# A change to a kernel

A Trainium2 kernel in raw Bass. Each change is traced through the code before it is run; then its result is given, and at the end why.

## The inputs

The reference program's inputs, by name, type and shape:

~~~text
x: float32 [64, 64, 1024]
itok_B_78_3631: int32 [64]
L0_cond_log_dt: float32 [64]
L0_cond_C: float32 [64, 64, 2]
L0_cond_log_A_real: float32 [64, 64]
L0_cond_A_imag: float32 [64, 64]
L0_cond_D: float32 [64]
L0_ffn_w_gate: float32 [2752, 1024]
L0_ffn_w_up: float32 [2752, 1024]
L0_ffn_w_down: float32 [1024, 2752]
~~~

## The kernel

This version passes the check below. Parts that the changes do not touch are left out, as marked.

~~~python
import math
from contextlib import ExitStack
import concourse.bass as bass
from concourse import mybir
ALU = mybir.AluOpType
ACT = mybir.ActivationFunctionType
F32 = mybir.dt.float32
F32R = mybir.dt.float32r
BF16 = mybir.dt.bfloat16
I32 = mybir.dt.int32
X = mybir.AxisListType.X
P = 128
QMAX = 127.0
S_MIN = 1e-8
ROUND = 1.5 * 2.0**23
TURN_RAD = 6.283185
def split_dims(x_shape, gate_shape):
    B, H, L = x_shape
    F = gate_shape[0]
    return dict(
        B=B, H=H, L=L, F=F,
        C=L // P,
        TILES=B * H // P,
        FC=-(-F // P),
        KROW=L + P,
    )
def unit_slot(d, par, u):
    start = par * (2 * d["F"] - 2 * d["L"]) + u * d["L"]
    return slice(start, start + d["L"])
def reduce_turns(dve, tick, phase, angle, turns, bound):
# ... lines 31 to 34 left out
    tick(dve.tensor_scalar(turns, angle, 1.0 / (2 * math.pi), ROUND, ALU.mult, ALU.add))
    tick(dve.tensor_scalar(turns, turns, ROUND, None, ALU.subtract))
# ... lines 37 to 43 left out
def load_rows(sp, x, x_bufs, x_loaded, i, par, B):
    for hh in range(2):
        sp.dma_start(x_bufs[par][hh * B:(hh + 1) * B, :],
                     x[:, bass.ds(2 * i + hh, 1), :].squeeze(1)).then_inc(x_loaded[par], 16)
def long_filters(nc, ctx, d, banks, log_dt, C, log_A_real, A_imag, D, lengths, k_rev, ident, ones, identb, rounder, mask, scratch,
                 x, w_gate, w_up, w_f32, toep, x_bufs, t_loaded, x_loaded, w_loaded):
    H, B, L, NC = d["H"], d["B"], d["L"], d["C"]
    N = log_A_real.shape[1]
    H2 = H // 2
    R = 32
# ... lines 54 to 64 left out
    def sem(name):
        return ctx.enter_context(nc.semaphore(name))
# ... lines 67 to 81 left out
    last_one = sb([1, R])
# ... lines 83 to 89 left out
    ps_cols = banks[7][:, 0:4 * H2].rearrange("p (k h) -> p k h", k=4)
    HB = 512 // R
    ps_k = [banks[b][0:R, :].rearrange("p (a r) -> p a r", a=HB) for b in (6, 5, 4, 3)]
# ... lines 93 to 109 left out
    halves = [slice(0, HB), slice(HB, 2 * HB)]
    assert H2 == 2 * HB
    powers = power[:].unsqueeze(2).to_broadcast([P, 2, H2, R])
    def over(k):
        return cols[:, k, :].unsqueeze(2).to_broadcast([P, H2, R])
# ... lines 115 to 120 left out
    def on_sync(sp):
# ... lines 122 to 126 left out
        sp.dma_start(len_i[:], lengths.rearrange("(a b) -> a b", a=1).to_broadcast([P, B])).then_inc(len_loaded, 16)
        for i in range(2):
            load_rows(sp, x, x_bufs, x_loaded, i, i, B)
        for i in range(2):
            for g, w in enumerate((w_gate, w_up)):
                sp.dma_start(w_f32[:, unit_slot(d, i, g)], w[i * P:(i + 1) * P, :]).then_inc(w_loaded[2 * i + g], 16)
# ... lines 133 to 146 left out
    def on_vector(dve):
# ... lines 148 to 153 left out
        tick(dve.tensor_scalar(e_n[:], logs[:], 1.0 / ln2, ROUND, ALU.mult, ALU.add))
        tick(dve.tensor_scalar(e_n[:], e_n[:], ROUND, None, ALU.subtract))
# ... lines 156 to 168 left out
        for hp in range(2):
            half = slice(hp * N, hp * N + N)
# ... lines 171 to 181 left out
        tick(dve.tensor_tensor(mask[:], len_f[:].unsqueeze(1).to_broadcast([P, NC, B]),
                               place_f[:].unsqueeze(2).to_broadcast([P, NC, B]), ALU.is_gt))
# ... lines 184 to 213 left out
        for half, hs in enumerate(halves):
            for kind in range(2):
                tick(dve.tensor_tensor(phase[:, kind, hs], over(1)[:, hs], powers[:, kind, hs], ALU.mult))
            tick(dve.tensor_scalar(turns[:, :, hs], phase[:, :, hs], ROUND, ROUND, ALU.add, ALU.subtract))
            tick(dve.tensor_tensor(phase[:, :, hs], phase[:, :, hs], turns[:, :, hs], ALU.subtract))
            reached["phase", half] = count[0]
        for half, hs in enumerate(halves):
# ... lines 221 to 223 left out
            tick(dve.scalar_tensor_tensor(out=co, in0=co, scalar=0.5, in1=de, op0=ALU.subtract, op1=ALU.mult))
# ... lines 225 to 230 left out
            tick(dve.tensor_tensor(high_re[:, hs], t1, t0, ALU.subtract))
# ... lines 232 to 235 left out
    def on_gpsimd(pool):
        pool.memset(ident[:], 0.0).then_inc(const_step, 1)
        pool.memset(last_one[:], 0.0).then_inc(const_step, 1)
# ... lines 239 to 241 left out
        pool.memset(rounder[:], ROUND)
# ... lines 243 to 248 left out
        pool.affine_select(out=last_one[:], in_=last_one[:], compare_op=ALU.not_equal, fill=1.0,
                           base=-(R - 1), pattern=[[1, R]], channel_multiplier=0).then_inc(const_step, 1)
        pool.wait_ge(const_step, 3)
        pool.tensor_copy(identb[:], ident[:]).then_inc(consts_ready, 1)
# ... lines 253 to 262 left out
        pool.tensor_tensor(s(W_IM), s(W_IM), s(C1), ALU.subtract).then_inc(pool_small, 1)
    def on_scalar(act):
# ... lines 265 to 271 left out
        for half, hs in enumerate(halves):
# ... lines 273 to 278 left out
    def copy_filters(act, half):
        for b in (2 * half, 2 * half + 1):
# ... lines 281 to 283 left out
            act.activation(k_sb[:, b % 2, first:first + HB, :], ps_k[b][:], ACT.Copy).then_inc(k_copied, 1)
    def on_tensor(pe):
        pe.wait_ge(consts_ready, 1)
        pe.wait_ge(dve_step, reached["small"])
        for k, src in enumerate((A, FRAC, CT_RE, CT_IM)):
            last = pe.transpose(ps_cols[:, k, :], s(src), ident[0:H2, 0:H2])
        last.then_inc(cols_done, 1)
        for b in range(len(ps_k)):
            hp, first = b % 2, b // 2 * HB
            pe.matmul(ps_k[b][:], last_one[:], d_rows[0:1, hp, first:first + HB, :], start=True, stop=False,
                      skip_group_check=True).then_inc(d_added, 1)
        make_filters(pe, 0)
    def make_filters(pe, half):
# ... lines 297 to 299 left out
        last = [None, None]
        for j in range(HB):
            for hp in range(2):
                rows = slice(N * hp, N * hp + N)
                pe.matmul(ps_k[2 * half + hp][:, j, :], high_re[rows, first + j, :], cosine[rows, 1, first + j, :],
                          start=False, stop=False, skip_group_check=True)
            for hp in range(2):
                rows = slice(N * hp, N * hp + N)
                last[hp] = pe.matmul(ps_k[2 * half + hp][:, j, :], high_im[rows, first + j, :],
                                     sine[rows, 1, first + j, :], start=False, stop=True, skip_group_check=True)
        for hp in range(2):
            last[hp].then_inc(k_done, 1)
    return dict(sync=on_sync, vector=on_vector, gpsimd=on_gpsimd, scalar=on_scalar, tensor=on_tensor,
                copy_filters=copy_filters, make_filters=make_filters, k_copied=k_copied, k_stored=k_stored)
def convolve_and_pack(nc, ctx, d, banks, filters, x, w_gate, w_up, w_down, k_rev, xq_dram, s_dram, ident, ones, identb, rounder, mask,
                      wgu, wd, sx_all, w_f32, toep, u, tail, x_bufs, t_loaded, x_loaded, w_loaded):
    B, H, L, F, NC, TILES, FC, KROW = (d[k] for k in ("B", "H", "L", "F", "C", "TILES", "FC", "KROW"))
    GU_ITERS = FC
    DOWN_TILES = L // P
    DOWN_FIRST = GU_ITERS + 1
    WEIGHT_ITERS = DOWN_FIRST + DOWN_TILES
    GU_UNITS = 2 * GU_ITERS
    BATCHES = -(-FC // NC)
    assert WEIGHT_ITERS <= TILES and BATCHES == 3 and F % 64 == 0 and FC % 2 == 0
    def sb(name, shape, dt=F32):
        return ctx.enter_context(nc.sbuf_tensor(name, shape, dt))
    def sem(name):
        return ctx.enter_context(nc.semaphore(name))
    w_int = sb("w_int", [P, FC * P], BF16)
    w_inv = sb("w_inv", [P, 2, 2])
    w_max = sb("w_max", [P, 2])
    w_s = sb("w_s", [P, 2])
    s_cols = sb("s_cols", [P, GU_UNITS + DOWN_TILES])
    s_rows = sb("s_rows", [GU_UNITS + DOWN_TILES, P])
    y = tail[:, 0:2 * L].rearrange("p (k c h b) -> p k c h b", k=2, c=NC, h=2)
    xq = tail[:, 2 * L:2 * L + L // 2].bitcast(BF16).rearrange("p (c t) -> p c t", c=NC)
    y_max, diag = tail[:, 5 * L // 2:5 * L // 2 + P], tail[:, 5 * L // 2 + P:5 * L // 2 + 2 * P]
    t_max = sb("t_max", [P, 1])
    t_s = sb("t_s", [P, 1])
    t_inv = sb("t_inv", [P, 1])
    ps_x = banks[0:2]
    ps_y = [b[:].rearrange("p (c b) -> p c b", c=NC) for b in banks[2:4]]
    ps_w = [b[:].bitcast(BF16).rearrange("p (c t) -> p c t", c=NC) for b in banks[4:6]]
    ps_m, ps_i = (b[:, 0:P] for b in banks[6:8])
    k_copied, k_stored = filters["k_copied"], filters["k_stored"]
    down_loaded = [sem(f"down_loaded{j}") for j in range(2)]
    x_turned = sem("x_turned")
    u_done = sem("u_done")
    conv_done = sem("conv_done")
    y_masked = sem("y_masked")
    y_max_done = sem("y_max_done")
    max_turned = sem("max_turned")
    scale_step = sem("scale_step")
    diag_ready = sem("diag_ready")
    inv_spread = sem("inv_spread")
# ... lines 355 to 361 stand in the diff
    w_int_ready = sem("w_int_ready")
    w_turned = sem("w_turned")
    w_placed = sem("w_placed")
    s_turned = sem("s_turned")
    s_copied = sem("s_copied")
    s_stored = sem("s_stored")
    def row_of(i):
        return min(P * i, F - P) if isinstance(i, int) else P * i
    stage = ["gu"]
    def gate_stage(i):
        return i < GU_ITERS if isinstance(i, int) else stage[0] == "gu"
    def has(i, end):
        return not isinstance(i, int) or i < end
    def slot(par, u):
        return unit_slot(d, par, u)
    def down_slot(par):
        return (par + DOWN_FIRST) % 2
    def down_half(par):
        return slice(down_slot(par) * F, (down_slot(par) + 1) * F)
    def down_stage(i):
        return DOWN_FIRST <= i < WEIGHT_ITERS if isinstance(i, int) else stage[0] == "down"
    def weight_turn(i):
        return i if gate_stage(i) else i - (DOWN_FIRST - GU_ITERS)
    def down_cols(k):
        return slice(k * L, min(F, (k + 1) * L))
    def turn_cols(k):
        return slice(k * L, min(FC * P, (k + 1) * L))
    def pieces(i, k):
        return 2 * i + k if gate_stage(i) else BATCHES * i + (GU_UNITS - BATCHES * DOWN_FIRST) + k
    def run(eng, body, between=lambda: None):
        body(0, 0)
        body(1, 1)
        stage[0] = "gu"
        with eng.Fori(2, GU_ITERS - 5, 2) as i:
            body(i, 0)
            body(i + 1, 1)
        for i in range(GU_ITERS - 4, DOWN_FIRST):
            body(i, i % 2)
        between()
        stage[0] = "down"
        with eng.Fori(DOWN_FIRST, WEIGHT_ITERS - 3, 2) as i:
            body(i, DOWN_FIRST % 2)
            body(i + 1, 1 - DOWN_FIRST % 2)
        for i in range(WEIGHT_ITERS - 2, TILES):
            body(i, i % 2)
    def on_sync(sp):
        def load_t(i, par, hh):
            load_toeplitz(sp, k_rev, toep, t_loaded, i, par, hh, L, KROW)
        def load_x(i, par):
            load_rows(sp, x, x_bufs, x_loaded, i, par, B)
        def load_gu(i, par, u):
            sp.dma_start(w_f32[:, slot(par, u)], (w_gate, w_up)[u][bass.ds(row_of(i), P), :]).then_inc(
                w_loaded[2 * par + u], 16)
        def load_down(i, par):
            sp.dma_start(w_f32[:, down_half(par)],
                         w_down[bass.ds((i - DOWN_FIRST) * P, P), :]).then_inc(down_loaded[down_slot(par)], 16)
        def body(i, par):
            if gate_stage(i):
# ... lines 420 to 433 stand in the diff
            if isinstance(i, int) and GU_ITERS - 2 <= i < GU_ITERS:
# ... lines 435 to 451 stand in the diff
            if has(i, TILES - 2):
                sp.wait_ge(conv_done, 2 * i + 2)
                load_t(i + 2, par, 1)
            if isinstance(i, int) and i == TILES - 1:
                store_xq(i)
        def store_xq(i):
            sp.wait_ge(xq_ready, i + 1)
            sp.dma_start(xq_dram[bass.ds(i, 1), :, :].squeeze(0), xq[:].rearrange("p c t -> p (c t)")).then_inc(xq_stored, 16)
        def store_scales(part):
            sp.wait_ge(s_copied, part + 1)
            full = FC - 1
            if part == 0:
                for g in range(2):
                    sp.dma_start(s_dram[g, 0:full * P].rearrange("(t p) -> t p", p=P),
                                 s_rows[g * FC:g * FC + full, :]).then_inc(s_stored, 16)
                    sp.dma_start(s_dram[g, full * P:F].rearrange("(a p) -> a p", a=1),
                                 s_rows[g * FC + full:(g + 1) * FC, P - (F - full * P):P]).then_inc(s_stored, 16)
                sp.wait_ge(s_stored, 64)
            else:
                sp.dma_start(s_dram[2, 0:L].rearrange("(t p) -> t p", p=P),
                             s_rows[0:DOWN_TILES, :]).then_inc(s_stored, 16)
# ... lines 473 to 479 stand in the diff
                pool.wait_ge(w_rounded, 2 * i + k + 1)
                src, out = w_f32[:, slot(par, k)][:, ::-1], w_int[:, k * L:(k + 1) * L]
            else:
                pool.wait_ge(w_rounded, i + GU_UNITS - DOWN_FIRST + 1)
                cols = down_cols(k)
                src, out = w_f32[:, down_half(par)][:, cols], w_int[:, cols]
            if turned is not None:
                pool.wait_ge(w_turned, turned)
            if not gate_stage(i) and k == BATCHES - 1:
                pool.tensor_tensor(w_int[:, F:FC * P], w_f32[:, down_half(par)][:, F - (FC * P - F):F],
                                   rounder[:].to_broadcast([P, FC * P - F]), ALU.subtract)
            pool.tensor_tensor(out, src, rounder[:].to_broadcast([P, out.shape[1]]),
                               ALU.subtract).then_inc(w_int_ready, 1)
        unround(0, 0, 0, None)
        def body(i, par):
            if gate_stage(i):
                unround(i, par, 1, pieces(i, 1) - 1 if not isinstance(i, int) or i >= 1 else None)
            elif down_stage(i):
                unround(i, par, 2, pieces(i, 0))
            if not gate_stage(i) and has(i, WEIGHT_ITERS - 1):
                unround(i + 1, 1 - par, 0, pieces(i, 0) + 1 if down_stage(i) else GU_UNITS)
            if gate_stage(i) and has(i, GU_ITERS - 1):
                unround(i + 1, 1 - par, 0, pieces(i, 0) + 1)
            if not gate_stage(i) and has(i, WEIGHT_ITERS - 1):
                unround(i + 1, 1 - par, 1, pieces(i, 1) + 1 if down_stage(i) else GU_UNITS)
        run(pool, body)
    def on_scalar(act):
        def take_u(i, par, k):
            half = slice(k * NC // 2, (k + 1) * NC // 2)
            act.wait_ge(x_turned, 2 * i + k + 1)
            if not isinstance(i, int) or i >= 2:
                act.wait_ge(conv_done, 2 * i - 2)
            act.activation(u[:, par, :, half, :], ps_x[k][:].rearrange("p (c h b) -> p h c b", h=2, b=B),
                           ACT.Copy).then_inc(u_done, 1)
        def round_gu(i, par, u):
            act.wait_ge(w_inv_ready, i + 1)
            cols = slot(par, u)
            act.activation(w_f32[:, cols], w_f32[:, cols], ACT.Copy, scale=w_inv[:, par, u:u + 1],
                           bias=ROUND).then_inc(w_rounded, 1)
        def round_down(i, par):
            act.wait_ge(w_inv_ready, weight_turn(i) + 1)
            cols = down_half(par)
            act.activation(w_f32[:, cols], w_f32[:, cols], ACT.Copy, scale=w_inv[:, par, 0:1],
                           bias=ROUND).then_inc(w_rounded, 1)
        def place_w(i, par, k):
            if isinstance(i, int) and i == 0 and k == 0:
                act.wait_ge(k_stored, 80)
            act.wait_ge(w_turned, pieces(i, k) + 1)
            if gate_stage(i):
                dst = wgu[:, :, bass.ds(row_of(i) + k * F, P)]
                act.activation(dst, ps_w[k][:], ACT.Copy).then_inc(w_placed, 1)
                return
            bank = ps_w[(BATCHES * down_slot(par) + k) % 2]
            cols = bass.ds((i - DOWN_FIRST) * P, P)
            whole = min(NC, FC - NC * k)
            act.activation(wd[:, NC * k:NC * k + whole, cols], bank[:, 0:whole, :], ACT.Copy).then_inc(w_placed, 1)
# ... lines 536 to 540 left out
        def body(i, par):
            if gate_stage(i):
                if not isinstance(i, int) or i >= 1:
                    place_w(i - 1, 1 - par, 1)
            elif isinstance(i, int) and i == GU_ITERS:
                place_w(i - 1, 1 - par, 1)
            if has(i, TILES - 1):
                take_u(i + 1, 1 - par, 0)
                take_u(i + 1, 1 - par, 1)
            if gate_stage(i):
                if has(i, GU_ITERS - 1):
                    round_gu(i + 1, 1 - par, 0)
            elif down_stage(i):
                place_w(i, par, 0)
                place_w(i, par, 1)
            if not gate_stage(i) and has(i, WEIGHT_ITERS - 1):
# ... lines 557 to 559 left out
            if gate_stage(i):
                if has(i, GU_ITERS - 1):
                    round_gu(i + 1, 1 - par, 1)
            elif down_stage(i):
                place_w(i, par, 2)
            if isinstance(i, int) and i == GU_ITERS:
                act.wait_ge(s_turned, 1)
                act.activation(s_rows[0:GU_UNITS, :], ps_m[0:GU_UNITS, :], ACT.Copy).then_inc(s_copied, 1)
            if isinstance(i, int) and i == WEIGHT_ITERS - 1:
                act.wait_ge(s_stored, 64)
                act.wait_ge(s_turned, 2)
                act.activation(s_rows[0:DOWN_TILES, :], ps_m[0:DOWN_TILES, :], ACT.Copy).then_inc(s_copied, 1)
        run(act, body)
    def on_vector(dve):
        def first_max(i, par):
            dve.wait_ge(w_loaded[2 * par], 8 * i - 8 * par + 16)
            dve.tensor_reduce(w_max[:, 0:1], w_f32[:, slot(par, 0)], X, ALU.max, apply_absolute_value=True)
        def scale_w(i, par):
            n = 2 if gate_stage(i) else 1
            if gate_stage(i):
                dve.wait_ge(w_loaded[2 * par + 1], 8 * i - 8 * par + 16)
                ins = dve.tensor_reduce(w_max[:, 1:2], w_f32[:, slot(par, 1)], X, ALU.max,
                                        apply_absolute_value=True)
            else:
                q = down_slot(par)
                dve.wait_ge(down_loaded[q], 8 * (i - DOWN_FIRST) - 8 * q + 16)
                ins = dve.tensor_reduce(w_max[:, 0:1], w_f32[:, down_half(par)], X, ALU.max,
# ... lines 587 to 592 left out
            if not isinstance(i, int) or i >= 2:
                if gate_stage(i):
                    rounded = 2 * i - 2
                else:
                    rounded = GU_UNITS if isinstance(i, int) and i < DOWN_FIRST + 2 else i + GU_UNITS - DOWN_FIRST - 1
                dve.wait_ge(w_rounded, rounded)
            dve.reciprocal(w_inv[:, par, 0:n], w_s[:, 0:n]).then_inc(w_inv_ready, 1)
            if gate_stage(i):
                kept = s_cols[:, 0:GU_UNITS].rearrange("p (u t) -> p t u", u=2)[:, bass.ds(i, 1), :].squeeze(1)
# ... lines 602 to 605 left out
        def mask_y(i, par, hh):
            if hh == 0 and (not isinstance(i, int) or i >= 2):
                dve.wait_ge(xq_ready, i - 1)
            dve.wait_ge(conv_done, 2 * i + hh + 1)
            dve.tensor_tensor(y[:, par, :, hh, :], ps_y[hh][:], mask[:], ALU.mult).then_inc(y_masked, 1)
# ... lines 611 to 620 left out
        def max_y(i, par):
            dve.wait_ge(y_masked, 2 * i + 2)
            dve.tensor_reduce(y_max[:], y[:, par].rearrange("p c h b -> p (h b) c"), X, ALU.max,
                              apply_absolute_value=True).then_inc(y_max_done, 1)
        def quantise_y(i, par):
            dve.wait_ge(inv_spread, i + 1)
            v = y[:, par].rearrange("p c h b -> p c (h b)")
            dve.tensor_tensor(v, v, ps_i[:].unsqueeze(1).to_broadcast([P, NC, P]), ALU.mult).then_inc(y_scaled, 1)
            dve.wait_ge(y_scaled, i + 1)
            if not isinstance(i, int) or i >= 1:
                dve.wait_ge(xq_stored, 16 * i)
            dve.tensor_scalar(xq[:], v, ROUND, ROUND, ALU.add, ALU.subtract).then_inc(xq_ready, 1)
# ... lines 633 to 635 left out
        def body(i, par):
            mask_y(i, par, 0)
            if not isinstance(i, int) or i >= 1:
                scale_y(i - 1)
            if gate_stage(i) and has(i, GU_ITERS - 1):
                scale_w(i + 1, 1 - par)
            mask_y(i, par, 1)
            last_one = isinstance(i, int) and i == TILES - 1
            if last_one:
                max_y(i, par)
            if not isinstance(i, int) or i >= 1:
                quantise_y(i - 1, 1 - par)
            if not last_one:
                max_y(i, par)
            if gate_stage(i) and has(i, GU_ITERS - 2):
                first_max(i + 2, par)
            elif not isinstance(i, int) or DOWN_FIRST - 2 <= i < WEIGHT_ITERS - 2:
                scale_w(i + 2, par)
        run(dve, body)
        return lambda: scale_y(TILES - 1), lambda: quantise_y(TILES - 1, (TILES - 1) % 2)
    def on_tensor(pe):
        def await_x(i, par):
            pe.wait_ge(x_loaded[par], 16 * i - 16 * par + 32)
        def turn_x(par, k):
            for c in range(NC // 2):
                first = (k * NC // 2 + c) * P
                last = pe.transpose(ps_x[k][:, c * P:(c + 1) * P], x_bufs[par][:, first:first + P], ident[:])
            last.then_inc(x_turned, 1)
        def convolve(i, par, hh):
# ... lines 665 to 667 left out
            if not isinstance(i, int) or i >= 1:
                pe.wait_ge(y_masked, 2 * i + hh - 1)
            out = ps_y[hh][:].rearrange("p c b -> p (c b)")
            ahead = u[:, par, hh].rearrange("p c b -> p (c b)")
            for dist in range(NC):
                block_cols = slice((NC - 1 - dist) * P, (NC - dist) * P)
                n = (NC - dist) * B
                last = pe.matmul(out[:, dist * B:NC * B], toep[:, slot, block_cols], ahead[:, 0:n],
                                 start=(dist == 0), stop=(dist == NC - 1), skip_group_check=True)
            last.then_inc(conv_done, 1)
        def turn_w(i, par, k):
            m = pieces(i, k)
            pe.wait_ge(w_int_ready, m + 1)
            if not isinstance(i, int) or m >= 2:
                pe.wait_ge(w_placed, m - 1)
            if gate_stage(i):
                bank, start, stop = ps_w[k], k * L, (k + 1) * L
            else:
                cols = turn_cols(k)
                bank, start, stop = ps_w[(BATCHES * down_slot(par) + k) % 2], cols.start, cols.stop
            for c, f in enumerate(range(start, stop, P)):
                last = pe.transpose(bank[:, c, :], w_int[:, f:f + P], identb[:])
            last.then_inc(w_turned, 1)
        def turn_max(i):
            pe.wait_ge(y_max_done, i + 1)
            pe.transpose(ps_m[:], y_max[:], ident[:]).then_inc(max_turned, 1)
        def spread_inv(i):
            pe.wait_ge(diag_ready, i + 1)
            pe.matmul(ps_i[:], ones[:], diag[:], start=True, stop=True).then_inc(inv_spread, 1)
        def turn_scales(first, n, at, steps):
            pe.wait_ge(diag_ready, at)
            pe.wait_ge(w_step, steps)
            pe.transpose(ps_m[0:n, :], s_cols[:, first:first + n], ident[:]).then_inc(s_turned, 1)
        await_x(0, 0)
        for k in range(2):
            turn_x(0, k)
        filters["make_filters"](pe, 1)
        def body(i, par):
            last_one = isinstance(i, int) and i == TILES - 1
            for hh in range(2):
                convolve(i, par, hh)
                if isinstance(i, int) and i == 0 and hh == 0:
                    pe.wait_ge(k_copied, 4)
                if not last_one and hh == 0:
                    await_x(i + 1, 1 - par)
                    for k in range(2):
                        turn_x(1 - par, k)
                if gate_stage(i) or down_stage(i):
                    turn_w(i, par, hh if gate_stage(i) else 2 * hh)
                    if hh == 0 and not gate_stage(i):
                        turn_w(i, par, 1)
                if not isinstance(i, int) or i >= 1:
                    if hh == 0:
                        turn_max(i - 1)
                    else:
                        spread_inv(i - 1)
            if isinstance(i, int) and i == GU_ITERS:
                turn_scales(0, GU_UNITS, i, 3 * GU_ITERS)
            if isinstance(i, int) and i == WEIGHT_ITERS - 1:
                turn_scales(GU_UNITS, DOWN_TILES, i, 3 * (GU_ITERS + DOWN_TILES))
                pe.wait_ge(s_copied, 2)
# ... lines 729 to 735 stand in the diff
def feed_forward(nc, ctx, d, banks, pack, chunk, tail, edge, x, out, xq_dram, s_dram, identb, rounder, wgu, wd, sx_all,
                 s_gate_up, rows):
    B, H, L, F, NC, TILES, FC = (d[k] for k in ("B", "H", "L", "F", "C", "TILES", "FC"))
    W = 512
    PAIRS = -(-F // W)
    HALVES = L // W
# ... lines 742 to 750 stand in the diff
        return ctx.enter_context(nc.semaphore(name))
    s_gate, s_up = s_gate_up[:, 0:F], s_gate_up[:, F:2 * F]
    h = chunk[:, 0:2 * F].rearrange("p (k f) -> p k f", k=2)
    s_down = (sb("s_down", [P, W]), edge)
    h_int = pack["w_int"]
    h_t = tail[:, 0:FC * P // 2].bitcast(BF16).rearrange("p (c r) -> p c r", c=FC)
    res = tail[:, FC * P // 2:FC * P // 2 + L]
    spare = [chunk[:, 2 * F + k * W:2 * F + (k + 1) * W] for k in range(3)]
    g_buf = spare[0:2]
    u_buf = (spare[2], sb("u_more", [P, W]))
    xq = tile_slots(rows, NC)
    h_max = sb("h_max", [P, 2, PAIRS])
    h_top = sb("h_top", [P, 1])
    h_s = sb("h_s", [P, 2])
    h_inv = sb("h_inv", [P, 2])
# ... lines 766 to 772 stand in the diff
    out_stored = sem("out_stored")
    gu_done = sem("gu_done")
    gu_scaled = sem("gu_scaled")
    silu_done = sem("silu_done")
    h_ready = sem("h_ready")
    h_maxed = sem("h_maxed")
    h_scale = sem("h_scale")
# ... lines 780 to 788 stand in the diff
    def run(eng, body):
        body(0, 0)
        body(1, 1)
        with eng.Fori(2, TILES - 3, 2) as t:
            body(t, 0)
            body(t + 1, 1)
        for t in range(TILES - 2, TILES):
            body(t, t % 2)
    def later(t, n):
        return not isinstance(t, int) or t >= n
    def on_sync(sp):
        def load_xq(t, par):
            sp.dma_start(xq[:, par].rearrange("p c t -> p (c t)"), xq_dram[t, :, :]).then_inc(xq_loaded[par], 16)
        def load_res(t):
            for hh in range(2):
                sp.dma_start(res[hh * B:(hh + 1) * B, :], x[:, 2 * t + hh, :]).then_inc(res_loaded, 16)
        def store(t):
            sp.wait_ge(out_ready, HALVES * t + HALVES)
            for hh in range(2):
                sp.dma_start(out[:, 2 * t + hh, :], res[hh * B:(hh + 1) * B, :]).then_inc(out_stored, 16)
        def turn_h(t, j):
            c0, n = j * (W // P), min(W // P, FC - j * (W // P))
            sp.wait_ge(h_int_ready, PAIRS * t + j + 1)
            if j == 0 and later(t, 1):
                sp.wait_ge(down_done, HALVES * t)
            sp.dma_start_transpose(h_t[:, c0:c0 + n, :], h_int[:, c0 * P:(c0 + n) * P]).then_inc(h_moved, 16)
        for o in range(HALVES):
            sp.dma_start(s_down[o][:], s_dram[2:3, o * W:(o + 1) * W].to_broadcast([P, W])).then_inc(s_down_loaded, 16)
        load_res(0)
        def body(t, par):
            if later(t, 1):
                for j in range(PAIRS):
                    turn_h(t - 1, j)
            if later(t, 2):
                store(t - 2)
                sp.wait_ge(out_stored, 32 * t - 32)
                load_res(t - 1)
            if not isinstance(t, int) or t + 2 < TILES:
                sp.wait_ge(gu_done, 2 * PAIRS * t + 2 * PAIRS)
# ... lines 828 to 833 stand in the diff
            if t + 1 < TILES:
                load_res(t + 1)
    def on_tensor(pe, turn_last_max, spread_last_inv):
        def gate_up(t, par, j):
            cols = piece(j)
            n = cols.stop - cols.start
            for k, (bank, first) in enumerate(((ps_g[j % 2], 0), (ps_u[j % 2], F))):
                if later(t, 1) or j >= 2:
                    pe.wait_ge(gu_scaled, 2 * PAIRS * t + 2 * j + k - 3)
                for c in range(NC):
                    last = pe.matmul(bank[:, 0:n], xq[:, par, c, :],
# ... lines 845 to 885 stand in the diff
                if not later(t, 1) and j == 0:
                    turn_last_max()
                if not later(t, 1) and j == 1:
                    spread_last_inv()
# ... lines 890 to 897 stand in the diff
            cols = piece(j)
            n = cols.stop - cols.start
            sx = sx_all[:, bass.ds(t, 1)]
            for k, (bank, buf, s) in enumerate(((ps_g[j % 2], g_buf, s_gate), (ps_u[j % 2], u_buf, s_up))):
                dve.wait_ge(gu_done, 2 * PAIRS * t + 2 * j + k + 1)
                dve.scalar_tensor_tensor(out=buf[j % 2][:, 0:n], in0=bank[:, 0:n], scalar=sx, in1=s[:, cols],
                                         op0=ALU.mult, op1=ALU.mult).then_inc(gu_scaled, 1)
        def product(t, par, j):
            cols = piece(j)
            n = cols.stop - cols.start
            m = PAIRS * t + j
            dve.wait_ge(silu_done, m + 1)
            dve.wait_ge(gu_scaled, 2 * m + 2)
            dve.tensor_tensor(h[:, par, cols], g_buf[j % 2][:, 0:n], u_buf[j % 2][:, 0:n], ALU.mult).then_inc(h_ready, 1)
            dve.wait_ge(h_ready, m + 1)
            dve.tensor_reduce(h_max[:, par, j:j + 1], h[:, par, cols], X, ALU.max,
                              apply_absolute_value=True).then_inc(h_maxed, 1)
        def scale_h(t, par):
            dve.wait_ge(h_maxed, PAIRS * t + PAIRS)
            dve.tensor_reduce(h_top[:], h_max[:, par, :], X, ALU.max).then_inc(h_scale, 1)
            dve.wait_ge(h_scale, 2 * t + 1)
            dve.tensor_scalar(h_s[:, par:par + 1], h_top[:], 1.0 / QMAX, S_MIN, ALU.mult, ALU.max).then_inc(h_scale, 1)
            dve.wait_ge(h_scale, 2 * t + 2)
            dve.reciprocal(h_inv[:, par:par + 1], h_s[:, par:par + 1]).then_inc(h_inv_ready, 1)
        def finish(t, par):
            dve.wait_ge(res_loaded, 32 * t + 32)
            for o in range(HALVES):
                cols = slice(o * W, (o + 1) * W)
                dve.wait_ge(down_done, HALVES * t + o + 1)
                dve.scalar_tensor_tensor(out=ps_o[o][:], in0=ps_o[o][:], scalar=h_s[:, par:par + 1], in1=s_down[o][:],
                                         op0=ALU.mult, op1=ALU.mult).then_inc(down_scaled, 1)
                dve.wait_ge(down_scaled, HALVES * t + o + 1)
# ... lines 930 to 936 stand in the diff
                    scale_last_y()
                if j >= 1:
                    product(t, par, j - 1)
                if not later(t, 1) and j == 1:
                    quantise_last_y()
                if j == 1 and later(t, 2):
                    finish(t - 2, par)
            product(t, par, PAIRS - 1)
            scale_h(t, par)
            if isinstance(t, int) and t == 1:
                dve.wait_ge(s_down_loaded, 32)
        run(dve, body)
        for j in range(PAIRS):
# ... lines 950 to 955 stand in the diff
    def on_scalar(act):
        def silu(t, j):
            n = piece(j).stop - piece(j).start
            act.wait_ge(gu_scaled, 2 * PAIRS * t + 2 * j + 1)
            act.activation(g_buf[j % 2][:, 0:n], g_buf[j % 2][:, 0:n], ACT.Silu).then_inc(silu_done, 1)
        def round_h(t, par, j):
            cols = piece(j)
            if j == 0:
# ... lines 964 to 979 stand in the diff
                    round_h(t - 1, 1 - par, 2 * j)
                    round_h(t - 1, 1 - par, 2 * j + 1)
                silu(t, j)
# ... lines 983 to 990 stand in the diff
            pool.wait_ge(h_rounded, m + 1)
            if later(t, 1):
                pool.wait_ge(h_moved, 16 * PAIRS * t)
            n = piece(j).stop - piece(j).start
            if j == PAIRS - 1:
                pool.tensor_tensor(h_int[:, F:FC * P], h[:, par, F - (FC * P - F):F],
                                   rounder[:].to_broadcast([P, FC * P - F]), ALU.subtract)
            pool.tensor_tensor(h_int[:, piece(j)], h[:, par, piece(j)], rounder[:].to_broadcast([P, n]),
                               ALU.subtract).then_inc(h_int_ready, 1)
        def body(t, par):
            if isinstance(t, int) and t == TILES - 1:
                return
            for j in range(PAIRS):
                unround(t, par, j)
        run(pool, body)
    return dict(sync=on_sync, vector=on_vector, gpsimd=on_gpsimd, scalar=on_scalar, tensor=on_tensor)
def build(nc, x, lengths, log_dt, C, log_A_real, A_imag, D, w_gate, w_up, w_down, out):
    d = split_dims(x.shape, w_gate.shape)
    k_rev = nc.dram_tensor("k_rev", [d["H"], d["KROW"]], F32).ap()
    xq_dram = nc.dram_tensor("xq_dram", [d["TILES"], P, d["L"]], BF16).ap()
    s_dram = nc.dram_tensor("s_dram", [3, d["F"]], F32).ap()
    with ExitStack() as ctx:
        def sb(name, shape, dt=F32):
            return ctx.enter_context(nc.sbuf_tensor(name, shape, dt))
        wgu = sb("wgu", [P, d["C"], 2 * d["F"]], BF16)
        wd = sb("wd", [P, d["FC"], d["L"]], BF16)
        sx_all = sb("sx_all", [P, d["TILES"]])
        identb = sb("identb", [P, P], BF16)
        rounder = sb("rounder", [P, 1])
        wide = sb("wide", [P, 2 * d["F"]])
        rows = sb("rows", [P, d["L"]])
        edge = sb("edge", [P, 512])
        ident, ones = edge[:, 0:P], edge[:, P:2 * P]
        mask = edge[:, 2 * P:4 * P].bitcast(BF16).rearrange("p (c b) -> p c b", c=d["C"])
        tail = sb("tail", [P, 11 * d["L"] // 4])
        chunk = sb("chunk", [P, 7 * d["L"]])
        toep = chunk[:, 0:4 * d["L"]].rearrange("p (k t) -> p k t", k=4)
        x_bufs = (rows, chunk[:, 4 * d["L"]:5 * d["L"]])
        u = chunk[:, 5 * d["L"]:7 * d["L"]].rearrange("p (k h c b) -> p k h c b", k=2, h=2, c=d["C"])
        scratch = wgu[:].rearrange("p c f -> p (c f)").bitcast(F32)
        banks = [ctx.enter_context(nc.psum_tensor(f"bank{j}", [P, 512], F32)) for j in range(8)]
        t_loaded = [ctx.enter_context(nc.semaphore(f"t_loaded{j}")) for j in range(4)]
        x_loaded = [ctx.enter_context(nc.semaphore(f"x_loaded{j}")) for j in range(2)]
        w_loaded = [ctx.enter_context(nc.semaphore(f"w_loaded{j}")) for j in range(4)]
        filters = long_filters(nc, ctx, d, banks, log_dt, C, log_A_real, A_imag, D, lengths, k_rev, ident, ones, identb,
                               rounder, mask, scratch, x, w_gate, w_up, wide, toep, x_bufs, t_loaded, x_loaded, w_loaded)
        pack = convolve_and_pack(nc, ctx, d, banks, filters, x, w_gate, w_up, w_down, k_rev, xq_dram, s_dram, ident, ones,
                                 identb, rounder, mask, wgu, wd, sx_all, wide, toep, u, tail, x_bufs, t_loaded, x_loaded,
                                 w_loaded)
        ffn = feed_forward(nc, ctx, d, banks, pack, chunk, tail, edge, x, out, xq_dram, s_dram, identb, rounder, wgu, wd, sx_all,
                           wide, rows)
        block = ctx.enter_context(nc.Block())
        @block.sync
        def _(sp):
            filters["sync"](sp)
            pack["sync"](sp)
            ffn["sync"](sp)
        @block.vector
        def _(dve):
            filters["vector"](dve)
            scale_last_y, quantise_last_y = pack["vector"](dve)
            ffn["vector"](dve, scale_last_y, quantise_last_y)
        @block.gpsimd
        def _(pool):
            filters["gpsimd"](pool)
            pack["gpsimd"](pool)
            ffn["gpsimd"](pool)
        @block.scalar
        def _(act):
            filters["scalar"](act)
            pack["scalar"](act)
            ffn["scalar"](act)
        @block.tensor
        def _(pe):
            filters["tensor"](pe)
            turn_last_max, spread_last_inv = pack["tensor"](pe)
# ... lines 1067 to 1084 left out
~~~

## The check

Each version is built for the chip and then run in the instruction-level simulator with its race detector on. The run must end, and the outputs must be finite and agree with the reference within bounds. A version can fail by a data race, a semaphore race, a deadlock, NaN or inf, wrong values, a read of memory that it has not written, or a refusal by the build. The simulator fills memory that was never written with NaN and refuses most reads of bytes that still belong to an earlier tile.

## Change 1, to the kernel above

~~~diff
--- before.py
+++ after.py
@@ -355,7 +355,8 @@
     y_scaled = sem("y_scaled")
     xq_ready = sem("xq_ready")
     xq_stored = sem("xq_stored")
-    ahead_loaded = sem("ahead_loaded")
+    rows_loaded = sem("rows_loaded")
+    scales_loaded = sem("scales_loaded")
     w_step = sem("w_step")
     w_inv_ready = sem("w_inv_ready")
     w_rounded = sem("w_rounded")
@@ -420,14 +421,14 @@
                 if has(i, GU_ITERS - 2):
                     sp.wait_ge(w_int_ready, pieces(i, 0) + 1)
                     load_gu(i + 2, par, 0)
-            elif down_stage(i) and has(i, WEIGHT_ITERS - 2):
-                sp.wait_ge(w_int_ready, pieces(i, BATCHES))
-                load_down(i + 2, par)
             if has(i, TILES - 2):
                 sp.wait_ge(x_turned, 2 * i + 2)
                 load_x(i + 2, par)
                 sp.wait_ge(conv_done, 2 * i + 1)
                 load_t(i + 2, par, 0)
+            if down_stage(i) and has(i, WEIGHT_ITERS - 2):
+                sp.wait_ge(w_int_ready, pieces(i, BATCHES))
+                load_down(i + 2, par)
             if gate_stage(i) and has(i, GU_ITERS - 2):
                 sp.wait_ge(w_int_ready, pieces(i, 1) + 1)
                 load_gu(i + 2, par, 1)
@@ -435,17 +436,18 @@
                 first = DOWN_FIRST + i - (GU_ITERS - 2)
                 sp.wait_ge(w_int_ready, pieces(i, 1) + 1)
                 load_down(first, first % 2)
-            if isinstance(i, int) and i == TILES - 1:
-                sp.wait_ge(w_int_ready, pieces(WEIGHT_ITERS - 1, BATCHES - 1) + 1)
-                for g in range(2):
-                    sp.dma_start(w_f32[:, g * F:(g + 1) * F],
-                                 s_dram[g:g + 1, 0:F].to_broadcast([P, F])).then_inc(ahead_loaded, 16)
-                sp.wait_ge(x_turned, 2 * TILES)
+            if isinstance(i, int) and i == TILES - 2:
+                sp.wait_ge(x_turned, 2 * i + 2)
                 sp.wait_ge(xq_stored, 32)
                 slots = tile_slots(x_bufs[0], NC)
                 for k in range(2):
                     sp.dma_start(slots[:, k].rearrange("p c t -> p (c t)"),
-                                 xq_dram[k:k + 1, :, :].squeeze(0)).then_inc(ahead_loaded, 16)
+                                 xq_dram[k:k + 1, :, :].squeeze(0)).then_inc(rows_loaded, 16)
+                sp.wait_ge(w_int_ready, pieces(WEIGHT_ITERS - 1, BATCHES - 1) + 1)
+                for g in range(2):
+                    sp.dma_start(w_f32[:, g * F:(g + 1) * F],
+                                 s_dram[g:g + 1, 0:F].to_broadcast([P, F])).then_inc(scales_loaded, 16)
+            if isinstance(i, int) and i == TILES - 1:
                 store_scales(1)
             if not isinstance(i, int) or i >= 1:
                 store_xq(i - 1)
@@ -473,7 +475,8 @@
                 sp.wait_ge(s_stored, 80)
         run(sp, body, lambda: store_scales(0))
         sp.wait_ge(xq_stored, 16 * TILES)
-        sp.wait_ge(ahead_loaded, 64)
+        sp.wait_ge(rows_loaded, 32)
+        sp.wait_ge(scales_loaded, 32)
     def on_gpsimd(pool):
         def unround(i, par, k, turned):
             if gate_stage(i):
@@ -729,7 +732,7 @@
         run(pe, body, lambda: pe.wait_ge(s_copied, 1))
         return lambda: turn_max(TILES - 1), lambda: spread_inv(TILES - 1)
     return dict(sync=on_sync, vector=on_vector, gpsimd=on_gpsimd, scalar=on_scalar, tensor=on_tensor,
-                w_int=w_int, conv_done=conv_done, y_masked=y_masked, w_placed=w_placed, ahead_loaded=ahead_loaded,
+                w_int=w_int, conv_done=conv_done, y_masked=y_masked, w_placed=w_placed, rows_loaded=rows_loaded, scales_loaded=scales_loaded,
                 w_pieces=GU_UNITS + BATCHES * DOWN_TILES)
 def tile_slots(rows, chunks):
     return rows[:].bitcast(BF16).rearrange("p (s c t) -> p s c t", s=2, c=chunks)
@@ -742,9 +745,6 @@
     assert PAIRS == 6 and HALVES == 2 and TILES % 2 == 0
     def piece(j):
         return slice(j * W, min(F, (j + 1) * W))
-    def chunks(j):
-        lo, hi = j * W, min(F, (j + 1) * W)
-        return [(f // P, f, min(P, hi - f)) for f in range(lo, hi, P)]
     def sb(name, shape, dt=F32):
         return ctx.enter_context(nc.sbuf_tensor(name, shape, dt))
     def sem(name):
@@ -766,7 +766,6 @@
     ps_g = [banks[0], banks[4]]
     ps_u = [banks[1], banks[5]]
     ps_o = banks[2:4]
-    ps_t = [b[:].bitcast(BF16)[:, 0:W].rearrange("p (c r) -> p c r", r=P) for b in banks[6:8]]
     s_down_loaded = sem("s_down_loaded")
     xq_loaded = [sem(f"xq_loaded{j}") for j in range(2)]
     res_loaded = sem("res_loaded")
@@ -780,9 +779,7 @@
     h_inv_ready = sem("h_inv_ready")
     h_rounded = sem("h_rounded")
     h_int_ready = sem("h_int_ready")
-    h_turned = sem("h_turned")
     h_moved = sem("h_moved")
-    h_placed = sem("h_placed")
     down_done = sem("down_done")
     down_scaled = sem("down_scaled")
     out_ready = sem("out_ready")
@@ -828,6 +825,8 @@
                 load_xq(t + 2, par)
         for t in range(TILES):
             body(t, t % 2)
+        for j in range(PAIRS):
+            turn_h(TILES - 1, j)
         for t in (TILES - 2, TILES - 1):
             store(t)
             sp.wait_ge(out_stored, 32 * t + 32)
@@ -845,41 +844,29 @@
                                      wgu[:, NC - 1 - c, first + cols.start:first + cols.stop],
                                      start=(c == 0), stop=(c == NC - 1))
                 last.then_inc(gu_done, 1)
-        def turn_h(t, j):
-            pe.wait_ge(h_int_ready, PAIRS * t + j + 1)
-            if j >= 2:
-                pe.wait_ge(h_placed, j - 1)
-            for k, (c, f, width) in enumerate(chunks(j)):
-                last = pe.transpose(ps_t[j % 2][0:width, k, :], h_int[:, f:f + width], identb[:])
-            last.then_inc(h_turned, 1)
         def down(t):
-            last_one = isinstance(t, int) and t == TILES - 1
             if not later(t, 1):
                 pe.wait_ge(pack["y_masked"], 2 * TILES)
+            last_one = isinstance(t, int) and t == TILES - 1
             if not last_one:
                 pe.wait_ge(h_moved, 16 * PAIRS * t + 16 * PAIRS)
             edge = F - (FC - 1) * P
             for o in range(HALVES):
                 if later(t, 1):
                     pe.wait_ge(out_ready, HALVES * t - HALVES + o + 1)
-                for c in range(FC if last_one else FC - 1):
+                for c in range(FC - 1):
                     if last_one and o == 0 and c % (W // P) == 0:
-                        pe.wait_ge(h_placed, c // (W // P) + 1)
-                    width = min(P, F - c * P)
-                    last = pe.matmul(ps_o[o][:], h_t[0:width, c, :], wd[0:width, c, o * W:(o + 1) * W],
-                                     start=(c == 0), stop=(c == FC - 1))
-                if last_one:
-                    last.then_inc(down_done, 1)
-            if not last_one:
-                for o in range(HALVES):
-                    rows = slice(o * edge, (o + 1) * edge)
-                    pe.matmul(ps_o[o][:], h_t[rows, FC - 1, :], wd[rows, FC - 1, o * W:(o + 1) * W],
-                              start=False, stop=True).then_inc(down_done, 1)
+                        pe.wait_ge(h_moved, 16 * PAIRS * t + 16 * (c // (W // P)) + 16)
+                    pe.matmul(ps_o[o][:], h_t[:, c, :], wd[:, c, o * W:(o + 1) * W], start=(c == 0), stop=False)
+            for o in range(HALVES):
+                rows = slice(o * edge, (o + 1) * edge)
+                pe.matmul(ps_o[o][:], h_t[rows, FC - 1, :], wd[rows, FC - 1, o * W:(o + 1) * W],
+                          start=False, stop=True).then_inc(down_done, 1)
         def body(t, par):
             if later(t, 2):
                 pe.wait_ge(xq_loaded[par], 8 * t - 8 * par)
             if not later(t, 1):
-                pe.wait_ge(pack["ahead_loaded"], 64)
+                pe.wait_ge(pack["rows_loaded"], 32)
                 pe.wait_ge(pack["w_placed"], pack["w_pieces"])
             for j in range(PAIRS):
                 gate_up(t, par, j)
@@ -890,8 +877,6 @@
             if later(t, 1):
                 down(t - 1)
         run(pe, body)
-        for j in range(PAIRS):
-            turn_h(TILES - 1, j)
         down(TILES - 1)
     def on_vector(dve, scale_last_y, quantise_last_y):
         def scale(t, j):
@@ -930,7 +915,7 @@
                 dve.tensor_tensor(res[:, cols], ps_o[o][:], res[:, cols], ALU.add).then_inc(out_ready, 1)
         def body(t, par):
             if not later(t, 1):
-                dve.wait_ge(pack["ahead_loaded"], 64)
+                dve.wait_ge(pack["scales_loaded"], 32)
             for j in range(PAIRS):
                 scale(t, j)
                 if not later(t, 1) and j == 0:
@@ -950,6 +935,8 @@
             m = PAIRS * (TILES - 1) + j
             dve.wait_ge(h_rounded, m + 1)
             dve.wait_ge(h_moved, 16 * PAIRS * (TILES - 1))
+            if j == PAIRS - 1:
+                dve.tensor_scalar(h_int[:, F:FC * P], h[:, 1, F - (FC * P - F):F], ROUND, None, ALU.subtract)
             dve.tensor_scalar(h_int[:, piece(j)], h[:, 1, piece(j)], ROUND, None, ALU.subtract).then_inc(h_int_ready, 1)
         finish(TILES - 2, 0)
         finish(TILES - 1, 1)
@@ -964,16 +951,6 @@
                 act.wait_ge(h_inv_ready, t + 1)
             act.activation(h[:, par, cols], h[:, par, cols], ACT.Copy, scale=h_inv[:, par:par + 1],
                            bias=ROUND).then_inc(h_rounded, 1)
-        def place_h(t, j):
-            act.wait_ge(h_turned, j + 1)
-            if j == 0:
-                act.wait_ge(down_done, HALVES * t)
-            whole = [c for c in chunks(j) if c[2] == P]
-            c0 = whole[0][0]
-            last = act.activation(h_t[:, c0:c0 + len(whole), :], ps_t[j % 2][:, 0:len(whole), :], ACT.Copy)
-            for c, _, width in chunks(j)[len(whole):]:
-                last = act.activation(h_t[0:width, c, :], ps_t[j % 2][0:width, len(whole), :], ACT.Copy)
-            last.then_inc(h_placed, 1)
         def body(t, par):
             for j in range(PAIRS):
                 if later(t, 1) and j < 3:
@@ -983,8 +960,6 @@
         run(act, body)
         for j in range(PAIRS):
             round_h(TILES - 1, 1, j)
-        for j in range(PAIRS):
-            place_h(TILES - 1, j)
     def on_gpsimd(pool):
         def unround(t, par, j):
             m = PAIRS * t + j
~~~

### Trace

1. The hunks, in order.
- Semaphores: `ahead_loaded` becomes `rows_loaded` and `scales_loaded`.
- Pack sync body: `load_down` moves below `load_x` and the first `load_t`. The xq rows and gate/up scales are loaded at i == TILES-2 instead of TILES-1.
- End of pack sync: it waits for 32 on each new semaphore. The returned dict carries both names.
- Feed-forward: `chunks`, `ps_t` (banks 6, 7), `h_turned` and `h_placed` go.
- Feed-forward sync: `turn_h(TILES-1, j)` is added after the loop.
- PE: its `turn_h` goes. `down` uses the split-edge form for every tile, and the last tile waits on partial values of `h_moved`. The first body waits `rows_loaded`.
- DVE: waits `scales_loaded`; one `tensor_scalar` into `h_int[:, F:FC*P]` is added for the last tile.
- ScalarE: `place_h` goes.

2. Sizes. HALVES == 2 gives L = 1024 and NC = 8. `ps_y` splits 512 columns into 8 by B, so B = 64. H2 = 2*HB = 32 gives H = 64 and TILES = 32. PAIRS == 6, FC even, FC+9 <= 32 and the two edge row groups of `edge` rows fit FC = 22, F = 2752, FC*P = 2816, edge = 64. Then GU_ITERS = 22, DOWN_FIRST = 23, WEIGHT_ITERS = 31.

3. Can the moved `load_down` deadlock? At i = 23, sync waits `x_turned` 48 and `conv_done` 47, then `w_int_ready` pieces(23,3) = 69+44-69+3 = 47. The convolution of tile 23 needs DVE to finish mask_y(22,0) and u; weights for tile 25 are first wanted by `scale_w(25)` at the end of DVE body 23. Nothing sync waits for needs tile 25's weights. At i = 28, the last, it loads tile 30 by the same relation. No cycle.

4. The early loads at i = 30. `x_turned` 62 means tile 30 has been turned out of `x_bufs[0]`; tile 31 lives in `x_bufs[1]`. `xq_stored` 32 covers rows 0 and 1: `quantise_y(i)` waits `16 * i`, so stores go one at a time and 32 means the first two. The destination `rows` is free and its source written.

5. Scales into `w_f32`. The wait is `w_int_ready` pieces(30,2)+1 = 90-25+2+1 = 68, every pool piece. The last, `unround(30, par, 2, 65)`, needs `w_turned` 65, that is piece 64 = pieces(29,2), turned in PE body 29. That body needs masks from DVE body 28 and x rows already issued. DVE body 29 reaches `quantise_y(28)`, which wants `xq_stored` 448, met by `store_xq(27)` issued at sync i = 28. The new position precedes `store_xq(29)`, whose absence only blocks `quantise_y(30)` in DVE body 31. So no deadlock. `s_dram[0:2]` was completed by `store_scales(0)` with `s_stored` 64; `store_scales(1)` writes row 2 only.

6. Is ordering lost where `x_turned, 2 * TILES` vanished? Chunk columns 4096..5119 (`x_bufs[1]`) are later overwritten by `h`. DVE's own `mask_y(31, ., 1)` waited `conv_done` 64, and PE turned tile 31 before that convolution. Columns of `u` under `g_buf` are covered by the same wait. Banks 4 and 5 are covered by the `w_placed` wait in PE body 0. The reads of u_done stand in omitted lines of `convolve`, untouched.

7. Do the split waits reach their users? PE reads `xq` only after `rows_loaded` 32, both row DMAs complete. DVE reads `s_gate` and `s_up` after `scales_loaded` 32, likewise the whole batch.

8. The new edge columns on DVE. For j = 5 it waits `h_rounded` m+1, the rounding of columns 2560..2751; it reads 2688..2751 and writes `h_int` 2752..2815. `dve.wait_ge(h_moved, 16 * PAIRS * (TILES - 1))` = 2976 frees `h_int` from tile 30. The following DVE instruction carries `h_int_ready`; VectorE is strict FIFO. Operands are SBUF, 64 columns on both sides. PE reads rows 0..63 for o = 0 and 64..127 for o = 1, the duplicate, as for earlier tiles.

9. `turn_h(31, j)` on sync: j = 0 waits `down_done` 62, so tile 30's reads of `h_t` are over. Piece 5 has n = min(4, 22-20) = 2 chunks, 20 and 21. DVE's final unrounding needs only h_moved 2976, issued in sync body 31. Before the new calls, sync needs `store(29)` and its completion; `finish(29)` runs in DVE body 31. `store(30)` comes afterwards and nothing in `turn_h` needs it. No cycle.

10. PE `down(31)`: `pe.wait_ge(h_moved, 16 * PAIRS * t + 16 * (c // (W // P)) + 16)`. The values are 2992 at c = 0, 3008 at c = 4, up to 3072 at c = 20. Each is meant to say that transpose j has landed. Are the six DMAs one at a time? `turn_h` waits only `h_int_ready` 187+j and, for j = 0, `down_done`. DVE's piece j+1 waits `h_rounded` and 2976, never 2992. ScalarE's `round_h` has no `h_moved` wait in the printed part. So transposes 0 and 1 can both be in flight on one semaphore.

11. Does the sync queue order their completions? The Trainium skill, under "DMA: Bandwidth & Descriptors", says completion is not FIFO per issuing engine, and that with two DMAs in flight on one semaphore a wait for the first multiple of 16 can pass before the first DMA has fully landed, because the second's engine completions fill the count. From 2976, fifteen increments from DMA 0 plus one from DMA 1 give 2992, and the matmul on `h_t[:, 0, :]` reads bytes DMA 0 may still write. No line closes this for 2992 through 3056; only 3072 covers a whole batch.

12. Is this a habit of the earlier code? The old `down` waited 16*96-style totals, `16 * PAIRS * t + 16 * PAIRS`, only for whole batches; the last tile used `h_placed`, incremented by ScalarE in order. `x_loaded`, `out_stored` and `res_loaded` waits likewise fall where nothing further is in flight. The partial wait on `h_moved` is new in kind.

13. Removed waits: `h_placed` and `h_turned` guarded banks 6 and 7 and `h_t`; both PE writers and readers are gone. `h_t` reuse is guarded by `down_done` 62.

14. Weighing: steps 3 to 9 close. Step 10 leaves a wait that differing increments can satisfy, with a read of `h_t` behind it. It should be flagged as a semaphore race at the 2992 wait, before the read itself is judged a data race. The remaining doubt is whether the detector treats transposes on one queue as ordered. The forecast is a semaphore race.

Verdict before the run: it fails with a semaphore race (chance of passing: 30 in 100).

### Result

The version failed with a semaphore race.

~~~text
SemaphoreRace: PE (I-5293) waits for semaphore $165 h_moved >= 2992, which can be met by SP (I-1079) (incremented it to 2992) and also by SP (I-1083) (incremented it to 3024): on hardware the wait may pass after either.
~~~

## Trying a fix

Steps 10 and 11 found this: PE's I-5293 is the c = 0 wait for 2992, I-1079 is transpose 0, and I-1083, reaching 3024, is transpose 2. SP must hold each tail transpose until its predecessor lands; this keeps PE's piecewise waits and needs no further semaphores.

~~~diff
--- before.py
+++ after.py
@@ -828,4 +828,5 @@
         for j in range(PAIRS):
             turn_h(TILES - 1, j)
+            sp.wait_ge(h_moved, 16 * PAIRS * (TILES - 1) + 16 * j + 16)
         for t in (TILES - 2, TILES - 1):
             store(t)
~~~

Each later transpose is now issued after the full increment of the one before, so all six PE thresholds, 2992 to 3072, have one meaning. SP waits only for its own transfer, and DVE's pieces need only 2976, so no cycle appears. The batch threshold 2976 stays guarded by `down_done` and `h_int_ready`. The remaining risk is a second fault in the new edge columns or early loads, hidden by this one. Chance of passing: 88 in 100.

The patched version passed the check.

The run confirms that the flagged wait now has one meaning; the edge columns and early loads passed only together with it, and the patched version was not run on a chip. The patch cures the fault with more order than needed: the six tail transposes no longer overlap each other, and the wait after j = 5 serves no PE threshold. "DVE's pieces need only 2976" holds of `h_moved` alone: `dve.wait_ge(h_rounded, m + 1)` also stands there.

## Why change 1 failed

The deciding rule comes from the message, and the Trainium skill's "DMA: Bandwidth & Descriptors" agrees: completion is not FIFO per issuing engine, so a count shared by transfers in flight does not identify one of them. A chip could therefore read stale `h_t`. No chip run is shown. Before the change, the last tile had no such DMA: PE waited `h_placed`, incremented by ScalarE.

The trace in hindsight. The trace's forecast was right, and steps 10 and 11 decided it. The pair named there was transposes 0 and 1; by the counts the message names transposes 0 and 2, the same mechanism.

False wording. Step 9, "needs only h_moved 2976": `h_rounded` is awaited too. Step 12, "16*96-style totals": a batch adds 16 * 6 = 96, so the total is 96 * (t + 1). Step 13, "both PE writers and readers are gone": true of `ps_t`, but `turn_last_max` and `spread_last_inv` still write banks 6 and 7.

The doubt in step 14, whether the detector orders transposes of one queue, is settled for this wait: it does not order their increments of `h_moved` while both are in flight. Step 10's reading of `round_h` is borne out, since its lines are all printed between the listing and the diff; step 6 rested partly on left-out lines of `convolve`. The patched version passed with the early loads, the moved `load_down` and the edge columns in place, so no fault in them showed.

To carry over. When a wait counts only some of the DMAs that share one semaphore, check that each DMA it does not count is ordered after the wait, or after the increments that the wait counts have all arrived. If neither holds, the count does not identify the earlier transfers, even when one queue issued them all. The patched version meets the second condition.
